# A change to a kernel

A Trainium2 kernel in raw Bass. Each change is traced through the code before it is run; then its result is given, and at the end why.

## The inputs

From the reference program:

~~~python
kernel_name = 'mk_flamingo_gated_d2_seqx_r8_112fb4'
~~~

The reference program's inputs, by name, type and shape:

~~~text
x: float32 [64, 64, 128]
ctx_1024: float32 [64, 64, 128]
g_xattn: float32 [2]
g_ffn: float32 [2]
L0_xattn_wq: float32 [128, 128]
L0_xattn_wk: float32 [128, 128]
L0_xattn_wv: float32 [128, 128]
L0_xattn_wo_w: float32 [128, 128]
L0_xattn_wo_b: float32 [128]
L0_ffn_gate_w: float32 [64, 128]
L0_ffn_gate_bias: float32 [64]
L0_ffn_Wg: float32 [64, 88, 128]
L0_ffn_Wu: float32 [64, 88, 128]
L0_ffn_Wd: float32 [64, 128, 88]
L0_ffn_Sg: float32 [176, 128]
L0_ffn_Su: float32 [176, 128]
L0_ffn_Sd: float32 [128, 176]
L1_xattn_W_q: float32 [128, 128]
L1_xattn_b_q: float32 [128]
L1_xattn_W_k: float32 [128, 128]
L1_xattn_b_k: float32 [128]
L1_xattn_W_v: float32 [128, 128]
L1_xattn_b_v: float32 [128]
L1_xattn_W_o: float32 [128, 128]
L1_xattn_b_o: float32 [128]
L1_ffn_Wg: float32 [128, 8]
L1_ffn_W1: float32 [8, 128, 512]
L1_ffn_b1: float32 [8, 512]
L1_ffn_W2: float32 [8, 512, 128]
L1_ffn_b2: float32 [8, 128]
~~~

## The kernel

This version passes the check below. Parts that the changes do not touch are left out, as marked.

~~~python
import numpy as np
from contextlib import ExitStack
import concourse.bass as bass
from concourse import mybir
ALU = mybir.AluOpType
ACT = mybir.ActivationFunctionType
AX = mybir.AxisListType
F32 = mybir.dt.float32
F32R = mybir.dt.float32r
BF16 = mybir.dt.bfloat16
P = 128
BATCH, SEQ, D = 64, 64, 128
TOK = BATCH * SEQ
HEADS, HD = 16, 8
EPS = 1e-5
MASKED = -1e30
GB = 4
GTOK = GB * SEQ
GROUPS = TOK // GTOK
LAGS = 8
STRIPS = 4
VW = 34
E0, I0, TOPK0, NG0, TOPG0 = 64, 88, 8, 8, 4
SHARED = 176
RSCALE = 2.5
# ... lines 26 to 29 left out
FTOK = 512
FGROUPS = TOK // FTOK
# ... lines 32 to 53 left out
def spread_rows(experts, rows, total):
    owner = np.arange(total) // rows
    one = (np.arange(experts)[:, None] == owner[None, :]).astype(np.float32)
    return np.concatenate([one, one])
def build(nc, A, out):
    x_dram = A["x"].rearrange("b s d -> (b s) d").rearrange("(t p) d -> p t d", p=P)
    out_dram = out.rearrange("b s d -> (b s) d").rearrange("(t p) d -> p t d", p=P)
    with ExitStack() as ctx:
        def sb(name, shape, dt=F32):
            return ctx.enter_context(nc.sbuf_tensor(name, shape, dt))
        def sem(name):
            return ctx.enter_context(nc.semaphore(name))
        bank = [ctx.enter_context(nc.psum_tensor(f"bank{i}", [P, 512], F32)) for i in range(8)]
        score = bank[0:4]
        w0, w1, w2, w3 = bank[4:8]
        x = sb("x", [P, TOK])
        xn2T = sb("xn2T", [P, TOK])
        rwT = sb("rwT", [P, TOK], F32R)
# ... lines 72 to 120 left out
        sc = sb("sc", [P, 2 * E0])
# ... lines 122 to 126 left out
        masked = sb("masked", [P, 2 * E0])
        top8 = sb("top8", [P, 2, 8])
        rest = sb("rest", [P, 2 * E0])
        wsel = sb("wsel", [P, 2 * E0])
        wsum = sb("wsum", [P, 2])
        rw = sb("rw", [P, 4 * E0])
        rwr = sb("rwr", [P, 2 * E0], F32R)
# ... lines 134 to 136 left out
        def layer_semaphores(L):
# ... lines 138 to 145 left out
            S = {name: sem(f"{name}{L}") for name in names}
# ... lines 147 to 151 left out
        block = ctx.enter_context(nc.Block())
        def first(value, n):
            return isinstance(value, int) and value == n
        held = {}
        def hold(eng, semaphore, value):
            eng.wait_ge(semaphore, value)
            if not isinstance(value, int):
                n = held.setdefault((eng.engine, semaphore.name), len(held))
                if eng.engine == mybir.EngineType.Pool:
                    eng.tensor_tensor(idle[:, n:n + 1], mhalf[:, 0:1], mhalf[:, 1:2], ALU.add)
                else:
                    eng.tensor_copy(idle[:, n:n + 1], cst[:, 0:1])
        def slots(eng, step):
            def has_group(j):
                return [0 <= j - lag < GROUPS for lag in range(LAGS)]
            for j in range(LAGS):
                step(j, j % 2, *has_group(j))
            with eng.Fori(0, (GROUPS - LAGS) // 2) as i:
                for h in range(2):
                    step(i * 2 + LAGS + h, h, *has_group(LAGS))
            for j in range(GROUPS, GROUPS + LAGS - 1):
                step(j, j % 2, *has_group(j))
        @block.sync
        def _(sp):
            sp.dma_start(cst[:], A["cst"]).then_inc(s_const, 16)
            S = layers[0]
            def small(L, S):
                pre = f"L{L}_"
                sp.dma_start(gates[:, 0:2], A["g_xattn"].rearrange("(a n) -> a n", a=1).to_broadcast([P, 2])).then_inc(S["weights"], 16)
                sp.dma_start(gates[:, 2:4], A["g_ffn"].rearrange("(a n) -> a n", a=1).to_broadcast([P, 2])).then_inc(S["weights"], 16)
                for n, s in enumerate(("q", "k")):
                    src = A[pre + "w" + s]
# ... lines 184 to 187 left out
                sp.dma_start(wr[:, 0:r.shape[1]], r).then_inc(S["weights"], 16)
                sp.dma_start(brow[:, 0, :], A[pre + "bo"].rearrange("(a n) -> a n", a=1).to_broadcast([P, P])).then_inc(S["weights"], 16)
                if L == 0:
                    sp.dma_start(brow[:, 1, 0:E0], A["L0_ffn_gate_bias"].rearrange("(a n) -> a n", a=1).to_broadcast([P, E0])).then_inc(S["weights"], 16)
                else:
                    sp.dma_start(brow[:, 1, :], A["L1_bv"].rearrange("(a n) -> a n", a=1).to_broadcast([P, P])).then_inc(S["weights"], 16)
                    sp.dma_start(bcol[:, 0:1], A["L1_bq"].rearrange("(n a) -> n a", a=1)).then_inc(S["weights"], 16)
                    sp.dma_start(bcol[:, 1:2], A["L1_bk"].rearrange("(n a) -> n a", a=1)).then_inc(S["weights"], 16)
# ... lines 196 to 207 left out
            sp.dma_start(wdn[:, 0:32 * P].rearrange("p (c d) -> p c d", d=P),
                         A["w2"].rearrange("(c p) d -> p c d", p=P)).then_inc(s_ffw, 16)
            sp.dma_start(b1[:], A["b1"]).then_inc(s_ffw, 16)
            for h in range(2):
# ... lines 212 to 215 left out
        N_SMALL = [9 * 16, 11 * 16]
        @block.tensor
        def _(pe):
            ident = cst[:, C_ID:C_ID + P]
            def attention(L):
                S = layers[L]
# ... lines 222 to 225 left out
                def step(j, par, n, f, m, v, b, c, r, k):
                    F, M, V, B, C, K = j - 1, j - 2, j - 3, j - 4, j - 5, j - 7
                    odd = 1 - par
                    def peeled(*js):
                        return isinstance(j, int) and j in js
                    def scores(u):
                        if u == 0:
                            pe.wait_ge(S["k_done"], M + 1)
                            pe.wait_ge(S["q_masked"], M + 1)
                        if not first(M, 0):
                            pe.wait_ge(S["probs"], M * 4 + (u - 3))
                        rows = slice(32 * u, 32 * u + 32)
                        for bb in range(GB):
                            for p in range(2):
                                c = (bb * 2 + p) * SEQ
                                mm = pe.matmul(score[u][:, c:c + SEQ], qm[rows, par, bb, 2 * p:2 * p + 2, :],
                                               kr[rows, par, bb * SEQ:(bb + 1) * SEQ],
                                               start=(bb == 0 and p == 0), stop=False, skip_group_check=True)
                        if L == 0:
                            mm = pe.matmul(score[u][:, :], idb[:], band[:].unsqueeze(1).to_broadcast([P, 8, 64]),
                                           start=False, stop=False, skip_group_check=True)
                        mm.then_inc(S["scores"], 1)
                    def shift(u):
                        pe.wait_ge(S["max_done"], M * 4 + (u + 1))
                        pe.matmul(score[u][:, :], idr[:], nmax[:, u, :].unsqueeze(2).to_broadcast([P, 8, 64]),
                                  start=False, stop=True, skip_group_check=True).then_inc(S["shifted"], 1)
                    def turn(u):
                        pe.wait_ge(S["probs"], V * 4 + (u + 1))
                        w = (w0, w3, w3, w3)[u]
                        if u == 0 and not (isinstance(j, int) and j - 2 >= GROUPS):
                            pe.wait_ge(S["k_read"], j - 1)
                        if u == 1 and k:
                            pe.wait_ge(S["rt_copied"], K + 1)
                        for bb in range(GB):
                            mm = pe.transpose(w[:, bb * P:(bb + 1) * P], work[:, u, bb * P:(bb + 1) * P], ident)
                        mm.then_inc(S["pt"], 1)
                    def values(u):
                        pe.wait_ge(S["pt_copied"], V * 4 + (u + 1))
                        w = w2
                        if u == 0:
                            pe.wait_ge(S["v_done" if L else "v_masked"], V + 1)
                        if not (u == 0 and first(V, 0)):
                            pe.wait_ge(S["o_done"], V * 4 + u)
                        for bb in range(GB):
                            mm = pe.matmul(w[:, bb * VW:(bb + 1) * VW], work2[:, u % 2, bb * P:(bb + 1) * P],
                                           vm[:, odd, bb, u, :], start=True, stop=True)
                        mm.then_inc(S["op"], 1)
                    def turn_x():
                        pe.wait_ge(S["xn"], F + 1)
                        if not v and not first(F, 0):
                            pe.wait_ge(S["k_read"], F)
                        for t in range(2):
                            mm = pe.transpose(w0[:, t * P:(t + 1) * P], xn[:, odd, t, :], ident)
                        mm.then_inc(S["xt"], 1)
                    def project(n, w, rhs, done):
                        for h in range(2 - L):
                            mm = pe.matmul(w[:, h * GTOK:(h + 1) * GTOK], wq[:, n, h * P:(h + 1) * P], rhs,
                                           start=True, stop=True)
                        mm.then_inc(done, 1)
                    def project_q():
                        pe.wait_ge(S["xt_copied"], F + 1)
                        project(0, w0, xnT[:, odd, :], S["qp"])
                    def project_k():
                        pe.wait_ge(S["ctx"][odd], (F - odd) * 16 + 32)
                        pe.wait_ge(S["q_read"], F + 1)
                        project(1, w0, ctxT[:, odd, :, 0, :], S["kp"])
                    def project_v():
                        if c:
                            pe.wait_ge(S["lg_read"], C + 1)
                        elif b:
                            pe.wait_ge(S["resid"], B + 1)
                        elif not first(F, 0):
                            pe.wait_ge(S["v_masked"], F)
                        for bb in range(GB):
                            mm = pe.matmul(w1[:, bb * P:(bb + 1) * P], ctxT[:, odd, bb, :, :], wv[:], start=True, stop=True)
                        mm.then_inc(S["vp"], 1)
                    def back_attn():
                        pe.wait_ge(S["o_done"], B * 4 + 4)
                        if peeled(GROUPS + 2, GROUPS + 3):
                            pe.wait_ge(S["lg_read"], C)
                        else:
                            pe.wait_ge(S["v_masked"], j - 1)
                        for bb in range(GB):
                            mm = pe.matmul(w1[:, bb * SEQ:(bb + 1) * SEQ], on[:, par, bb, :], cst[:, C_ID2:C_ID2 + 64],
                                           start=True, stop=True)
                        mm.then_inc(S["at"], 1)
                    def back_out():
                        pe.wait_ge(S["at_copied"], B + 1)
                        for t in range(2):
                            mm = pe.matmul(w1[:, t * P:(t + 1) * P], aT[:, t * P:(t + 1) * P], wo[:], start=True, stop=True)
                        mm.then_inc(S["y"], 1)
                    def back_turn():
                        pe.wait_ge(S["xn2"], C + 1)
                        if b:
                            pe.wait_ge(S["resid"], B + 1)
                        else:
                            pe.wait_ge(S["lg_read"], C)
                        for t in range(2):
                            mm = pe.transpose(w1[:, t * P:(t + 1) * P], xn2[:, t, :], ident)
                        mm.then_inc(S["x2t"], 1)
                    def back_logits():
                        pe.wait_ge(S["x2t_copied"], C + 1)
                        E = (E0, E1)[L]
                        for t in range(2):
                            mm = pe.matmul(w1[:, t * E:(t + 1) * E], ysb[:, t * P:(t + 1) * P], wr[:, 0:E], start=True, stop=True)
                        mm.then_inc(S["lg"], 1)
                    def back_weights():
                        E = (E0, E1)[L]
                        pe.wait_ge(S["route_v"], K + 1)
                        if not v:
                            pe.wait_ge(S["rt_copied"], K)
                        for t in range(2):
                            mm = pe.transpose(w3[0:2 * E, t * P:(t + 1) * P], rw[:, t * 2 * E:(t + 1) * 2 * E], ident)
                        mm.then_inc(S["rt"], 1)
                    if m: scores(0)
                    if k: back_weights()
                    if v: turn(0)
                    if b: back_attn()
                    if m: scores(1)
                    if v: values(0); turn(1)
                    if m: shift(0)
                    if b: back_out()
                    if f: turn_x()
                    if m: scores(2)
                    if v: values(1); turn(2)
                    if m: shift(1)
                    if f: project_q()
                    if c: back_turn()
                    if m: scores(3)
                    if v: values(2); turn(3)
                    if m: shift(2)
                    if f: project_k()
                    if c: back_logits()
                    if v: values(3)
                    if m: shift(3)
                    if f: project_v()
                slots(pe, step)
            def mixture(L):
                S = layers[L]
                chunks = (46, 32)[L]
                routed = (44, 32)[L]
                pe.wait_ge(s_ffw, (4 * 16, 9 * 16)[L])
                pe.wait_ge(s_sel, 16 * (L + 1))
                pe.wait_ge(S["x2_kept"], GROUPS)
                pe.wait_ge(S["rt_copied"], GROUPS)
                pe.wait_ge(S["x2t_copied"], GROUPS)
                pe.wait_ge(S["o_done"], GROUPS * 4)
                with pe.Fori(0, FGROUPS) as g:
                    k0 = g * chunks
                    toks = bass.ds(g * FTOK, FTOK)
                    def at(c):
                        return c * P if c <= routed else routed * P + (c - routed) * (SHARED // 2)
                    def down(c):
                        rows = SHARED // 2 if (L == 0 and c >= routed) else P
                        pe.wait_ge(S["hid"], k0 + (c + 1))
                        pe.matmul(bank[6][:, :], wdn[0:rows, c * P:(c + 1) * P], work2[0:rows, c % 3, :],
                                  start=(c == 0), stop=(c == chunks - 1 and L == 0), skip_group_check=True).then_inc(S["down"], 1)
                    for c in range(chunks):
                        rows = SHARED // 2 if (L == 0 and c >= routed) else P
                        if c >= 2:
                            pe.wait_ge(S["act"], k0 + (c - 1))
                            if L == 1:
                                pe.wait_ge(S["hid"], k0 + (c - 1))
                        pe.matmul(bank[c % 2][0:rows, :], wup[:, at(c):at(c) + rows], xn2T[:, toks],
                                  start=True, stop=True).then_inc(S["gate"], 1)
                        if L == 0:
                            if c >= 2:
                                pe.wait_ge(S["prod"], k0 + (c - 1))
                            pe.matmul(bank[2 + c % 2][0:rows, :], wup[:, ROWS0 + at(c):ROWS0 + at(c) + rows], xn2T[:, toks],
                                      start=True, stop=True).then_inc(S["up"], 1)
                        if c < routed:
                            if c >= 2 and L == 0:
                                pe.wait_ge(S["hid"], k0 + (c - 1))
                            lhsT = sel[:, c * P:(c + 1) * P] if L == 0 else sel1[:, (c // 4) * P:(c // 4 + 1) * P]
                            pe.matmul(bank[4 + c % 2][:, :], lhsT, rwT[0:lhsT.shape[0], toks],
                                      start=True, stop=True).then_inc(S["spread"], 1)
                        if c >= 2:
                            down(c - 2)
                    down(chunks - 2)
                    down(chunks - 1)
                    if L:
                        pe.matmul(bank[6][:, :], b2[:], rwT[0:2 * E1, toks].bitcast(F32), start=False, stop=True,
                                  skip_group_check=True).then_inc(S["down"], 1)
                    pe.wait_ge(S["y_copied"], g + 1)
                    for t in range(4):
                        mm = pe.transpose(bank[7][:, t * P:(t + 1) * P], ysb[:, t * P:(t + 1) * P], cst[:, C_ID:C_ID + P])
                    mm.then_inc(S["yt"], 1)
                    pe.wait_ge(S["x_done"], g + 1)
            for L in range(2):
# ... lines 415 to 417 left out
        def _(act):
            for L in range(2):
                S = layers[L]
                E = (E0, E1)[L]
# ... lines 422 to 424 left out
                def step(j, par, n, f, m, v, b, c, r, k):
                    F, M, V, B, C, K = j - 1, j - 2, j - 3, j - 4, j - 5, j - 7
                    odd = 1 - par
                    def load_context():
                        if not (first(j, 0) or first(j, 1)):
                            act.wait_ge(S["vp"], j - 1)
                        src = A["ctxT"][:, bass.ds(j * GTOK, GTOK)].rearrange("d (b s) -> d b s", s=SEQ)
                        for u in range(2):
                            act.dma_start(ctxT[:, par, :, u, :], src).then_inc(S["ctx"][par], 16)
                    def copy_turned(u):
                        act.wait_ge(S["pt"], V * 4 + (u + 1))
                        act.activation(work2[:, u % 2, :], (w0, w3, w3, w3)[u][:, :], ACT.Copy).then_inc(S["pt_copied"], 1)
                    def exps(u):
                        act.wait_ge(S["shifted"], M * 4 + (u + 1))
                        act.activation(work[:, u, :], score[u][:, :], ACT.Exp, scale=scale).then_inc(S["probs"], 1)
                    def keep_weights():
                        act.wait_ge(S["rt"], K + 1)
                        act.activation(rwT[0:2 * E, bass.ds(K * GTOK, GTOK)], w3[0:2 * E, 0:GTOK], ACT.Copy).then_inc(S["rt_copied"], 1)
                    def copy_attn():
                        act.wait_ge(S["at"], B + 1)
                        act.activation(aT[:], w1[:, 0:GTOK], ACT.Copy).then_inc(S["at_copied"], 1)
                    def copy_xn():
                        act.wait_ge(S["xt"], F + 1)
                        act.activation(xnT[:, odd, :], w0[:, 0:GTOK], ACT.Copy).then_inc(S["xt_copied"], 1)
                    def copy_xn2():
                        if isinstance(C, int) and C > 0:
                            act.wait_ge(S["x2_kept"], C)
                        act.wait_ge(S["x2t"], C + 1)
                        act.activation(ysb[:, 0:GTOK], w1[:, 0:GTOK], ACT.Copy).then_inc(S["x2t_copied"], 1)
                    def mask_queries():
                        if L == 0:
                            act.wait_ge(S["q_roped"], F + 1)
                        else:
                            act.wait_ge(S["qp"], F + 1)
                            if first(F, 0):
                                act.wait_ge(S["prep"], 1)
                        for h in range(4):
                            if L == 0:
                                a = act.activation(qm[:, odd, :, h, :], qr[:].rearrange("p (b s) -> p b s", s=SEQ), ACT.Copy,
                                                   scale=cst[:, C_HM + h:C_HM + h + 1])
                            else:
                                a = act.activation(qm[:, odd, :, h, :], w0[:, 0:GTOK].rearrange("p (b s) -> p b s", s=SEQ), ACT.Identity,
                                                   bias=bq4[:, h:h + 1], scale=cst[:, C_HM + h:C_HM + h + 1])
                        a.then_inc(S["q_masked"], 1)
                    def read_logits():
                        if L == 1 and not first(C, 0):
                            act.wait_ge(S["p2v"], C)
                        act.wait_ge(S["lg"], C + 1)
                        if L == 0:
                            act.activation(sg[:], w1[:, 0:2 * E0], ACT.Exp, scale=-1.0).then_inc(S["lg_read"], 1)
                        else:
                            act.activation(sg[:, 0:2 * E1], w1[:, 0:2 * E1], ACT.Copy).then_inc(S["lg_read"], 1)
                    def keep_xn2():
                        act.wait_ge(S["x2t_copied"], C + 1)
                        act.activation(xn2T[:, bass.ds(C * GTOK, GTOK)], ysb[:, 0:GTOK], ACT.Copy).then_inc(S["x2_kept"], 1)
                    if n: load_context()
                    if k: keep_weights()
                    if v: copy_turned(0)
                    if b: copy_attn()
                    if v: copy_turned(1)
                    if m: exps(0)
                    if f: copy_xn()
                    if v: copy_turned(2)
                    if m: exps(1)
                    if f and L == 1: mask_queries()
                    if c: copy_xn2()
                    if v: copy_turned(3)
                    if m: exps(2)
                    if c: read_logits(); keep_xn2()
                    if f and L == 0: mask_queries()
                    if m: exps(3)
                    if c and L == 1:
                        act.wait_ge(S["v2a"], C + 1)
                        act.activation(sc[:, 0:2 * E1], choice[:, 0:2 * E1], ACT.Exp).then_inc(S["a2v"], 1)
                slots(act, step)
                chunks = (46, 32)[L]
                routed = (44, 32)[L]
                with act.Fori(0, FGROUPS) as g:
                    for c in range(chunks):
                        rows = SHARED // 2 if (L == 0 and c >= routed) else P
                        act.wait_ge(S["gate"], g * chunks + (c + 1))
                        if c >= 2:
                            act.wait_ge(S["hid"] if L else S["prod"], g * chunks + (c - 1))
                        if L == 0:
                            act.activation(work[0:rows, c % 2, :], bank[c % 2][0:rows, :], ACT.Silu).then_inc(S["act"], 1)
                        else:
                            act.activation(work[:, c % 2, :], bank[c % 2][:, :], ACT.Gelu_apprx_tanh,
                                           bias=b1[:, c:c + 1]).then_inc(S["act"], 1)
                    act.wait_ge(S["down"], (g + 1) * (chunks + L))
                    act.activation(ysb[:], bank[6][:, :], ACT.Copy).then_inc(S["y_copied"], 1)
        @block.vector
        def _(dve):
# ... lines 517 to 521 left out
            dve.tensor_copy(vm[:, :, :, :, 32:34].rearrange("p a b s c -> p (a b s) c"),
                            cst[:, C_JM:C_JM + 2].unsqueeze(1).to_broadcast([P, 2 * GB * STRIPS, 2])).then_inc(s_ones, 1)
            for L in range(2):
                S = layers[L]
                E = (E0, E1)[L]
                dve.wait_ge(S["tanh"], 1)
                dve.tensor_scalar(gbo[:], brow[:, 0, :], gates[:, L:L + 1], None, ALU.mult)
                if L:
                    dve.tensor_tensor(bvm[:].rearrange("p (s c) -> p s c", c=32), brow[:, 1, :].rearrange("p (s c) -> p s c", c=32),
                                      cst[:, C_VM:C_VM + 32].unsqueeze(1).to_broadcast([P, 4, 32]), ALU.mult)
                dve.tensor_scalar(bq4[:], cst[:, C_HM:C_HM + 4], bcol[:, 0:1] if L else 0.0, None, ALU.mult).then_inc(S["prep"], 1)
                def step(j, par, n, f, m, v, b, c, r, k):
                    F, M, V, B, C, R = j - 1, j - 2, j - 3, j - 4, j - 5, j - 6
                    odd = 1 - par
                    def norm_stats():
                        for t in range(2):
                            a = dve.bn_stats(st[:, par, t, :], x[:, bass.ds(j * GTOK + t * P, P)])
                        a.then_inc(S["stats"], 1)
                        hold(dve, S["stats"], j + 1)
                        for t in range(2):
                            a = dve.bn_aggr(mv[:, par, t, :], st[:, par, t, :])
                        a.then_inc(S["varp"], 1)
                    def norm_apply():
                        dve.wait_ge(S["rstd"], j * 2 + 2)
                        for t in range(2):
                            a = dve.tensor_scalar(xn[:, par, t, :], x[:, bass.ds(j * GTOK + t * P, P)],
                                                  mv[:, par, t, 0:1], rs[:, par, t:t + 1], ALU.subtract, ALU.mult)
                        a.then_inc(S["xn"], 1)
                    def max_rows(u):
                        dve.wait_ge(S["scores"], M * 4 + (u + 1))
                        dve.tensor_reduce(nmax[:, u, :], score[u][:].rearrange("p (a k) -> p a k", k=SEQ), AX.X, ALU.max,
                                          negate=True).then_inc(S["max_done"], 1)
                    def outs(u):
                        w = w2
                        dve.wait_ge(S["op"], V * 4 + (u + 1))
                        o = w[:, 0:GB * VW].rearrange("p (b c) -> p b c", c=VW)
                        dve.reciprocal(rden[:, odd, :, :], o[:, :, 32:34]).then_inc(S["rden"], 1)
                        dve.wait_ge(S["rden"], V * 4 + (u + 1))
                        dve.tensor_tensor(rdm[:, odd, :, :, :], rden[:, odd, :, :].unsqueeze(3).to_broadcast([P, GB, 2, 2]),
                                          cst[:, C_JM:C_JM + 2].unsqueeze(1).unsqueeze(1).to_broadcast([P, GB, 2, 2]),
                                          ALU.mult).then_inc(S["rdm"], 1)
                        dve.wait_ge(S["rdm"], V * 4 + (u + 1))
                        dve.tensor_tensor(on[:, odd, :, 32 * u:32 * u + 32].rearrange("p b (h d) -> p b h d", d=HD),
                                          o[:, :, 0:32].rearrange("p b (h d) -> p b h d", d=HD),
                                          rdm[:, odd, :, :, :].rearrange("p b q r -> p b (q r)").unsqueeze(3).to_broadcast([P, GB, 4, HD]),
                                          ALU.mult).then_inc(S["o_done"], 1)
                    def rotate(n, w, ready, read):
                        dve.wait_ge(ready, F + 1)
                        if n == 0:
                            if not first(F, 0):
                                dve.wait_ge(S["q_roped"], F)
                        else:
                            if not first(F, 0):
                                dve.wait_ge(S["k_done"], F)
                        for h in range(2):
                            a = dve.tensor_tensor(rope[:, 2 * n + h, :].rearrange("p (b s) -> p b s", s=SEQ),
                                                  w[:, h * GTOK:(h + 1) * GTOK].rearrange("p (b s) -> p b s", s=SEQ),
                                                  cst[:, C_COS + 64 * h:C_COS + 64 * h + 64].unsqueeze(1).to_broadcast([P, GB, 64]),
                                                  ALU.mult)
                        a.then_inc(read, 1)
                    def mask_values():
                        dve.wait_ge(S["vp"], F + 1)
                        dve.tensor_tensor(vm[:, odd, :, :, 0:32],
                                          w1[:].rearrange("p (b s c) -> p b s c", b=GB, c=32),
                                          cst[:, C_VM:C_VM + 32].unsqueeze(1).unsqueeze(1).to_broadcast([P, GB, 4, 32]),
                                          ALU.mult).then_inc(S["v_masked"], 1)
                    def residual():
                        dve.wait_ge(S["y"], B + 1)
                        dve.wait_ge(S["xb"], B + 1)
                        xs = x[:, bass.ds(B * GTOK, GTOK)]
                        dve.scalar_tensor_tensor(xs, w1[:, 0:GTOK], gates[:, L:L + 1], xb[:, par, :], ALU.mult, ALU.add).then_inc(S["resid"], 1)
                        hold(dve, S["resid"], B + 1)
                        for t in range(2):
                            a = dve.bn_stats(st2[:, t, :], x[:, bass.ds(B * GTOK + t * P, P)])
                        a.then_inc(S["stats2"], 1)
                        hold(dve, S["stats2"], B + 1)
                        for t in range(2):
                            a = dve.bn_aggr(mv2[:, par, t, :], st2[:, t, :])
                        a.then_inc(S["varp2"], 1)
                    def norm2_apply():
                        dve.wait_ge(S["rstd2"], C * 2 + 2)
                        for t in range(2):
                            a = dve.tensor_scalar(xn2[:, t, :], x[:, bass.ds(C * GTOK + t * P, P)],
                                                  mv2[:, odd, t, 0:1], rs2[:, odd, t:t + 1], ALU.subtract, ALU.mult)
                        a.then_inc(S["xn2"], 1)
                    def route_scores():
                        dve.wait_ge(S["lg_read"], C + 1)
                        dve.tensor_scalar(sc[:], sg[:], 1.0, None, ALU.add).then_inc(S["v2a"], 1)
                        dve.wait_ge(S["v2a"], C * 3 + 1)
                        dve.reciprocal(sc[:], sc[:]).then_inc(S["v2a"], 1)
                        dve.wait_ge(S["v2a"], C * 3 + 2)
                        dve.tensor_tensor(choice[:].rearrange("p (t e) -> p t e", e=E0), sc[:].rearrange("p (t e) -> p t e", e=E0),
                                          brow[:, 1, 0:E0].unsqueeze(1).to_broadcast([P, 2, E0]), ALU.add).then_inc(S["v2a"], 1)
                        hold(dve, S["v2a"], C * 3 + 3)
                        for g in range(16):
                            a = dve.max(gtop[:, g, :], choice[:, g * 8:(g + 1) * 8])
                        a.then_inc(S["v2p"], 1)
                    def route_logits():
                        lg = sg[:, 0:2 * E1].rearrange("p (t e) -> p t e", e=E1)
                        dve.wait_ge(S["lg_read"], C + 1)
                        dve.tensor_reduce(top8[:, 0, 0:2], lg, AX.X, ALU.max).then_inc(S["v2p"], 1)
                        dve.wait_ge(S["v2p"], C + 1)
                        dve.tensor_tensor(choice[:, 0:2 * E1].rearrange("p (t e) -> p t e", e=E1), lg,
                                          top8[:, 0, 0:2].unsqueeze(2).to_broadcast([P, 2, E1]), ALU.subtract).then_inc(S["v2a"], 1)
                    def route_weights():
                        steps = (10, 5)[L]
                        n = [0]
                        def link(ins):
                            n[0] += 1
                            ins.then_inc(S["chain"], 1)
                            hold(dve, S["chain"], R * steps + n[0])
                        ws = wsel[:, 0:2 * E]
                        wt = ws.rearrange("p (t e) -> p t e", e=E)
                        parts = rw[:, 0:4 * E].rearrange("p (t a e) -> p t a e", t=2, a=2)
                        kept = rwr[:, 0:2 * E]
                        hold(dve, S["p2v"], R + 1)
                        if not first(R, 0):
                            hold(dve, S["rt"], R)
                        if L == 0:
                            for t in range(2):
                                ch = masked[:, t * E:(t + 1) * E]
                                link(dve.max(top8[:, t, :], ch))
                                link(dve.match_replace(rest[:, t * E:(t + 1) * E], top8[:, t, :], ch, MASKED))
                            link(dve.scalar_tensor_tensor(ws, rest[:], MASKED * 0.5, sc[:], ALU.is_lt, ALU.mult))
                        else:
                            dve.wait_ge(S["a2v"], R + 1)
                            link(dve.tensor_tensor(ws, sc[:, 0:2 * E], masked[:, 0:2 * E], ALU.mult))
                        link(dve.tensor_reduce(wsum[:], wt, AX.X, ALU.add))
                        if L == 0:
                            link(dve.tensor_scalar(wsum[:], wsum[:], 1e-20, None, ALU.add))
                        link(dve.reciprocal(wsum[:], wsum[:]))
                        link(dve.scalar_tensor_tensor(wt, wt, (RSCALE, 1.0)[L], wsum[:].unsqueeze(2).to_broadcast([P, 2, E]),
                                                      ALU.mult, ALU.mult))
                        link(dve.tensor_copy(kept, ws))
                        dve.tensor_copy(parts[:, :, 0, :], kept.bitcast(F32).rearrange("p (t e) -> p t e", e=E))
                        dve.tensor_tensor(parts[:, :, 1, :], wt, kept.bitcast(F32).rearrange("p (t e) -> p t e", e=E),
                                          ALU.subtract).then_inc(S["route_v"], 1)
                        assert n[0] == steps, n[0]
                    def bias_keys():
                        dve.wait_ge(S["kp"], F + 1)
                        dve.tensor_scalar(kr[:, odd, :], w0[:, 0:GTOK], bcol[:, 1:2], None, ALU.add).then_inc(S["k_done"], 1)
                    if c: norm2_apply()
                    if m: max_rows(0)
                    if n: norm_stats()
                    if m: max_rows(1)
                    if v: outs(0)
                    if b: residual()
                    if m: max_rows(2)
                    if v: outs(1)
                    if f and L == 0: rotate(0, w0, S["qp"], S["q_read"])
                    if m: max_rows(3)
                    if v: outs(2)
                    if f and L == 0: rotate(1, w0, S["kp"], S["k_read"])
                    if f and L == 1: bias_keys()
                    if v: outs(3)
                    if f: mask_values()
                    if n: norm_apply()
                    if r: route_weights()
                    if c and L == 0: route_scores()
                    if c and L == 1: route_logits()
                slots(dve, step)
                chunks = (46, 32)[L]
                routed = (44, 32)[L]
                dve.wait_ge(S["pt_copied"], GROUPS * 4)
                with dve.Fori(0, FGROUPS) as g:
                    k0 = g * chunks
                    def weigh(c):
                        if L == 0:
                            dve.wait_ge(S["prod"], k0 + (c + 1))
                        else:
                            dve.wait_ge(S["act"], k0 + (c + 1))
                        dve.wait_ge(S["spread"], g * routed + (c + 1))
                        if c >= 3:
                            dve.wait_ge(S["down"], g * (chunks + L) + (c - 2))
                        src = work[:, 2 + c % 2, :] if L == 0 else work[:, c % 2, :]
                        dve.tensor_tensor(work2[:, c % 3, :], src, bank[4 + c % 2][:, :], ALU.mult).then_inc(S["hid"], 1)
                    for c in range(chunks):
                        if L == 0:
# ... lines 700 to 702 left out
                            dve.tensor_tensor(work[0:rows, 2 + c % 2, :], work[0:rows, c % 2, :], bank[2 + c % 2][0:rows, :],
                                              ALU.mult).then_inc(S["prod"], 1)
                            if c >= routed:
                                dve.wait_ge(S["prod"], k0 + (c + 1))
# ... lines 707 to 711 left out
                    xs = x[:, bass.ds(g * FTOK, FTOK)]
                    dve.scalar_tensor_tensor(xs, bank[7][:, :], gates[:, 2 + L:3 + L], xs, ALU.mult, ALU.add).then_inc(S["x_done"], 1)
                dve.wait_ge(S["x_done"], FGROUPS)
        @block.gpsimd
        def _(pool):
# ... lines 717 to 719 left out
            for L in range(2):
                S = layers[L]
# ... lines 722 to 724 left out
                def step(j, par, n, f, m, v, b, c, r, k):
                    F, V, B, R = j - 1, j - 3, j - 4, j - 6
                    odd = 1 - par
                    def add_bias():
                        if not (first(V, 0) or first(V, 1)):
                            pool.wait_ge(S["resid"], V - 1)
                        pool.tensor_tensor(xb[:, odd, :].rearrange("p (t d) -> p t d", d=P),
                                           x[:, bass.ds(V * GTOK, GTOK)].rearrange("p (t d) -> p t d", d=P),
                                           gbo[:].unsqueeze(1).to_broadcast([P, 2, P]), ALU.add).then_inc(S["xb"], 1)
                    def deviation(varp, rstd, group, var, plus, inverse):
                        hold(pool, varp, group + 1)
                        pool.tensor_scalar(plus, var, EPS, None, ALU.add).then_inc(rstd, 1)
                        pool.wait_ge(rstd, group * 2 + 1)
                        pool.tensor_tensor(inverse, plus, mhalf[:], ALU.pow).then_inc(rstd, 1)
                    def rope_queries():
                        pool.wait_ge(S["q_read"], F + 1)
                        if not first(F, 0):
                            pool.wait_ge(S["q_masked"], F)
                        pool.tensor_tensor(qr[:], rope[:, 0, :], rope[:, 1, :], ALU.add).then_inc(S["q_roped"], 1)
                    def rope_keys():
                        pool.wait_ge(S["k_read"], F + 1)
                        pool.tensor_tensor(kr[:, odd, :], rope[:, 2, :], rope[:, 3, :], ALU.add).then_inc(S["k_done"], 1)
                    def bias_values():
                        pool.wait_ge(S["v_masked"], F + 1)
                        vals = vm[:, odd, :, :, 0:32]
                        pool.tensor_tensor(vals, vals, bvm[:].rearrange("p (s c) -> p s c", c=32).unsqueeze(1).to_broadcast([P, GB, 4, 32]),
                                           ALU.add).then_inc(S["v_done"], 1)
                    if r and L == 0:
                        pool.wait_ge(S["v2p"], R + 1)
# ... lines 754 to 761 left out
                    if f and L == 1: bias_values()
                def ranks(link, val):
                    for t in range(2):
                        vj = val[:, t * 8:t * 8 + 8].unsqueeze(1).to_broadcast([P, 8, 8])
# ... lines 766 to 779 left out
                def route0(B):
                    n = [0]
                    def link(ins):
                        n[0] += 1
                        ins.then_inc(S["route_p"], 1)
                        hold(pool, S["route_p"], B * 14 + n[0])
                    link(pool.tensor_tensor(gsum[:], gtop[:, :, 0], gtop[:, :, 1], ALU.add))
# ... lines 787 to 790 left out
                    pool.tensor_tensor(masked[:].rearrange("p (g e) -> p g e", e=8), choice[:].rearrange("p (g e) -> p g e", e=8),
                                       rank[:].unsqueeze(2).to_broadcast([P, 16, 8]), ALU.mult).then_inc(S["p2v"], 1)
                    assert n[0] == 14, n[0]
                def route1(B):
                    n = [0]
                    def link(ins):
                        n[0] += 1
                        ins.then_inc(S["route_p"], 1)
                        hold(pool, S["route_p"], B * 12 + n[0])
                    ranks(link, sg)
                    if not first(B, 0):
                        hold(pool, S["route_v"], B)
                    pool.tensor_scalar(masked[:, 0:16], rank[:], 2.0, None, ALU.is_lt).then_inc(S["p2v"], 1)
                    assert n[0] == 12, n[0]
                slots(pool, step)
def kernel(**inputs):
    import concourse.bacc as _bacc
    from concourse.bass_utils import run_bass_kernel_spmd as _run
    I = {k: np.asarray(v) for k, v in inputs.items()}
# ... lines 810 to 832 left out
    for name, v in a.items():
        v = np.ascontiguousarray(v)
        arrays[f"in_{name}"] = v
        args[name] = nc.dram_tensor(f"in_{name}", v.shape, mybir.dt.from_np(v.dtype), kind="ExternalInput").ap()
    out = nc.dram_tensor("out_0", (BATCH, SEQ, D), F32, kind="ExternalOutput").ap()
# ... lines 838 to 841 left out
~~~

## The check

Each version is built for the chip and then run in the instruction-level simulator with its race detector on. The run must end, and the outputs must be finite and agree with the reference within bounds. A version can fail by a data race, a semaphore race, a deadlock, NaN or inf, wrong values, a read of memory that it has not written, or a refusal by the build. The simulator fills memory that was never written with NaN and refuses most reads of bytes that still belong to an earlier tile.

## Change 1, to the kernel above

~~~diff
--- before.py
+++ after.py
@@ -254,8 +254,6 @@
                         w = (w0, w3, w3, w3)[u]
                         if u == 0 and not (isinstance(j, int) and j - 2 >= GROUPS):
                             pe.wait_ge(S["k_read"], j - 1)
-                        if u == 1 and k:
-                            pe.wait_ge(S["rt_copied"], K + 1)
                         for bb in range(GB):
                             mm = pe.transpose(w[:, bb * P:(bb + 1) * P], work[:, u, bb * P:(bb + 1) * P], ident)
                         mm.then_inc(S["pt"], 1)
@@ -332,13 +330,12 @@
                     def back_weights():
                         E = (E0, E1)[L]
                         pe.wait_ge(S["route_v"], K + 1)
-                        if not v:
+                        if not first(K, 0):
                             pe.wait_ge(S["rt_copied"], K)
                         for t in range(2):
-                            mm = pe.transpose(w3[0:2 * E, t * P:(t + 1) * P], rw[:, t * 2 * E:(t + 1) * 2 * E], ident)
+                            mm = pe.transpose(w2[0:2 * E, GTOK + t * P:GTOK + (t + 1) * P], rw[:, t * 2 * E:(t + 1) * 2 * E], ident)
                         mm.then_inc(S["rt"], 1)
                     if m: scores(0)
-                    if k: back_weights()
                     if v: turn(0)
                     if b: back_attn()
                     if m: scores(1)
@@ -350,6 +347,7 @@
                     if v: values(1); turn(2)
                     if m: shift(1)
                     if f: project_q()
+                    if k: back_weights()
                     if c: back_turn()
                     if m: scores(3)
                     if v: values(2); turn(3)
@@ -439,7 +437,7 @@
                         act.activation(work[:, u, :], score[u][:, :], ACT.Exp, scale=scale).then_inc(S["probs"], 1)
                     def keep_weights():
                         act.wait_ge(S["rt"], K + 1)
-                        act.activation(rwT[0:2 * E, bass.ds(K * GTOK, GTOK)], w3[0:2 * E, 0:GTOK], ACT.Copy).then_inc(S["rt_copied"], 1)
+                        act.activation(rwT[0:2 * E, bass.ds(K * GTOK, GTOK)], w2[0:2 * E, GTOK:2 * GTOK], ACT.Copy).then_inc(S["rt_copied"], 1)
                     def copy_attn():
                         act.wait_ge(S["at"], B + 1)
                         act.activation(aT[:], w1[:, 0:GTOK], ACT.Copy).then_inc(S["at_copied"], 1)
@@ -478,7 +476,6 @@
                         act.wait_ge(S["x2t_copied"], C + 1)
                         act.activation(xn2T[:, bass.ds(C * GTOK, GTOK)], ysb[:, 0:GTOK], ACT.Copy).then_inc(S["x2_kept"], 1)
                     if n: load_context()
-                    if k: keep_weights()
                     if v: copy_turned(0)
                     if b: copy_attn()
                     if v: copy_turned(1)
@@ -487,6 +484,7 @@
                     if v: copy_turned(2)
                     if m: exps(1)
                     if f and L == 1: mask_queries()
+                    if k: keep_weights()
                     if c: copy_xn2()
                     if v: copy_turned(3)
                     if m: exps(2)
@@ -604,59 +602,74 @@
                             a = dve.tensor_scalar(xn2[:, t, :], x[:, bass.ds(C * GTOK + t * P, P)],
                                                   mv2[:, odd, t, 0:1], rs2[:, odd, t:t + 1], ALU.subtract, ALU.mult)
                         a.then_inc(S["xn2"], 1)
-                    def route_scores():
+                    def score_one():
                         dve.wait_ge(S["lg_read"], C + 1)
                         dve.tensor_scalar(sc[:], sg[:], 1.0, None, ALU.add).then_inc(S["v2a"], 1)
+                    def score_two():
                         dve.wait_ge(S["v2a"], C * 3 + 1)
                         dve.reciprocal(sc[:], sc[:]).then_inc(S["v2a"], 1)
+                    def score_three():
                         dve.wait_ge(S["v2a"], C * 3 + 2)
                         dve.tensor_tensor(choice[:].rearrange("p (t e) -> p t e", e=E0), sc[:].rearrange("p (t e) -> p t e", e=E0),
                                           brow[:, 1, 0:E0].unsqueeze(1).to_broadcast([P, 2, E0]), ALU.add).then_inc(S["v2a"], 1)
+                    def score_four():
                         hold(dve, S["v2a"], C * 3 + 3)
                         for g in range(16):
                             a = dve.max(gtop[:, g, :], choice[:, g * 8:(g + 1) * 8])
                         a.then_inc(S["v2p"], 1)
-                    def route_logits():
+                    def score_logits():
                         lg = sg[:, 0:2 * E1].rearrange("p (t e) -> p t e", e=E1)
                         dve.wait_ge(S["lg_read"], C + 1)
                         dve.tensor_reduce(top8[:, 0, 0:2], lg, AX.X, ALU.max).then_inc(S["v2p"], 1)
                         dve.wait_ge(S["v2p"], C + 1)
                         dve.tensor_tensor(choice[:, 0:2 * E1].rearrange("p (t e) -> p t e", e=E1), lg,
                                           top8[:, 0, 0:2].unsqueeze(2).to_broadcast([P, 2, E1]), ALU.subtract).then_inc(S["v2a"], 1)
-                    def route_weights():
-                        steps = (10, 5)[L]
-                        n = [0]
-                        def link(ins):
-                            n[0] += 1
-                            ins.then_inc(S["chain"], 1)
-                            hold(dve, S["chain"], R * steps + n[0])
-                        ws = wsel[:, 0:2 * E]
-                        wt = ws.rearrange("p (t e) -> p t e", e=E)
+                    ws = wsel[:, 0:2 * E]
+                    wt = ws.rearrange("p (t e) -> p t e", e=E)
+                    kept = rwr[:, 0:2 * E]
+                    links = (9, 5)[L]
+                    def pick_one():
+                        hold(dve, S["p2v"], R + 1)
+                        for t in range(2):
+                            a = dve.max(top8[:, t, :], masked[:, t * E:(t + 1) * E])
+                        a.then_inc(S["chain"], 1)
+                    def pick_two():
+                        hold(dve, S["chain"], R * links + 1)
+                        for t in range(2):
+                            a = dve.match_replace(rest[:, t * E:(t + 1) * E], top8[:, t, :], masked[:, t * E:(t + 1) * E], MASKED)
+                        a.then_inc(S["chain"], 1)
+                    def pick_three():
+                        dve.wait_ge(S["chain"], R * links + 2)
+                        dve.scalar_tensor_tensor(ws, rest[:], MASKED * 0.5, sc[:], ALU.is_lt, ALU.mult).then_inc(S["chain"], 1)
+                    def pick_best_two():
+                        dve.wait_ge(S["a2v"], R + 1)
+                        dve.wait_ge(S["p2v"], R + 1)
+                        dve.tensor_tensor(ws, sc[:, 0:2 * E], masked[:, 0:2 * E], ALU.mult).then_inc(S["chain"], 1)
+                    def weigh_one():
+                        dve.wait_ge(S["chain"], R * links + links - 4 - (L == 0))
+                        dve.tensor_reduce(wsum[:], wt, AX.X, ALU.add).then_inc(S["chain"], 1)
+                    def weigh_two():
+                        if L == 0:
+                            dve.wait_ge(S["chain"], R * links + links - 4)
+                            dve.tensor_scalar(wsum[:], wsum[:], 1e-20, None, ALU.add).then_inc(S["chain"], 1)
+                    def weigh_three():
+                        dve.wait_ge(S["chain"], R * links + links - 3)
+                        dve.reciprocal(wsum[:], wsum[:]).then_inc(S["chain"], 1)
+                    def weigh_four():
+                        hold(dve, S["chain"], R * links + links - 2)
+                        dve.scalar_tensor_tensor(wt, wt, (RSCALE, 1.0)[L], wsum[:].unsqueeze(2).to_broadcast([P, 2, E]),
+                                                 ALU.mult, ALU.mult).then_inc(S["chain"], 1)
+                    def weigh_five():
+                        dve.wait_ge(S["chain"], R * links + links - 1)
+                        dve.tensor_copy(kept, ws).then_inc(S["chain"], 1)
+                    def weigh_six():
                         parts = rw[:, 0:4 * E].rearrange("p (t a e) -> p t a e", t=2, a=2)
-                        kept = rwr[:, 0:2 * E]
-                        hold(dve, S["p2v"], R + 1)
+                        dve.wait_ge(S["chain"], R * links + links)
                         if not first(R, 0):
-                            hold(dve, S["rt"], R)
-                        if L == 0:
-                            for t in range(2):
-                                ch = masked[:, t * E:(t + 1) * E]
-                                link(dve.max(top8[:, t, :], ch))
-                                link(dve.match_replace(rest[:, t * E:(t + 1) * E], top8[:, t, :], ch, MASKED))
-                            link(dve.scalar_tensor_tensor(ws, rest[:], MASKED * 0.5, sc[:], ALU.is_lt, ALU.mult))
-                        else:
-                            dve.wait_ge(S["a2v"], R + 1)
-                            link(dve.tensor_tensor(ws, sc[:, 0:2 * E], masked[:, 0:2 * E], ALU.mult))
-                        link(dve.tensor_reduce(wsum[:], wt, AX.X, ALU.add))
-                        if L == 0:
-                            link(dve.tensor_scalar(wsum[:], wsum[:], 1e-20, None, ALU.add))
-                        link(dve.reciprocal(wsum[:], wsum[:]))
-                        link(dve.scalar_tensor_tensor(wt, wt, (RSCALE, 1.0)[L], wsum[:].unsqueeze(2).to_broadcast([P, 2, E]),
-                                                      ALU.mult, ALU.mult))
-                        link(dve.tensor_copy(kept, ws))
+                            dve.wait_ge(S["rt"], R)
                         dve.tensor_copy(parts[:, :, 0, :], kept.bitcast(F32).rearrange("p (t e) -> p t e", e=E))
                         dve.tensor_tensor(parts[:, :, 1, :], wt, kept.bitcast(F32).rearrange("p (t e) -> p t e", e=E),
                                           ALU.subtract).then_inc(S["route_v"], 1)
-                        assert n[0] == steps, n[0]
                     def bias_keys():
                         dve.wait_ge(S["kp"], F + 1)
                         dve.tensor_scalar(kr[:, odd, :], w0[:, 0:GTOK], bcol[:, 1:2], None, ALU.add).then_inc(S["k_done"], 1)
@@ -668,17 +681,29 @@
                     if b: residual()
                     if m: max_rows(2)
                     if v: outs(1)
+                    if r and L == 0: pick_one()
                     if f and L == 0: rotate(0, w0, S["qp"], S["q_read"])
+                    if r and L == 0: pick_two()
                     if m: max_rows(3)
+                    if r and L == 0: pick_three()
+                    if r and L == 1: pick_best_two()
                     if v: outs(2)
+                    if r: weigh_one()
                     if f and L == 0: rotate(1, w0, S["kp"], S["k_read"])
                     if f and L == 1: bias_keys()
+                    if r: weigh_two()
+                    if c and L == 0: score_one()
+                    if c and L == 1: score_logits()
+                    if r: weigh_three()
                     if v: outs(3)
+                    if r: weigh_four()
+                    if c and L == 0: score_two()
+                    if r: weigh_five()
                     if f: mask_values()
+                    if r: weigh_six()
+                    if c and L == 0: score_three()
                     if n: norm_apply()
-                    if r: route_weights()
-                    if c and L == 0: route_scores()
-                    if c and L == 1: route_logits()
+                    if c and L == 0: score_four()
                 slots(dve, step)
                 chunks = (46, 32)[L]
                 routed = (44, 32)[L]
~~~

### Trace

1. Hunks in order.
- PE `turn(1)`: drops the wait `rt_copied >= K + 1`.
- PE `back_weights`: the target moves from `w3[.., 0:256]` (bank 7) to `w2[.., 256:512]` (bank 6). The wait `rt_copied >= K` now holds for every K but a literal 0. The call moves after `project_q()`.
- ACT `keep_weights`: reads `w2[0:2E, 256:512]`, and its call moves after `mask_queries` for L == 1, before `copy_xn2`.
- DVE `route_scores` is cut into `score_one` to `score_four`, and `route_logits` is renamed `score_logits`.
- DVE `route_weights` is cut into `pick_*` and `weigh_*`. `chain` is now counted with `links = (9, 5)[L]` in place of `steps = (10, 5)[L]`, and the assert is gone.
- The DVE step body interleaves these pieces with `max_rows`, `outs`, `rotate`, `mask_values` and `norm_apply`.

2. Bank 7 without the `turn(1)` wait. After the change `w3` is used in attention only by `turn(1..3)` and `copy_turned(1..3)`. `turn(2)` follows `values(1)`, which waits `pt_copied >= V*4+2`, and `turn(3)` follows `values(2)`, which waits `V*4+3`. For `turn(1)` of the next group, `values(3)` of the group before has waited `V*4+4`. The removed wait guarded only the routing tenant, which has left, so bank 7 is settled.

3. Bank 6 with a new tenant. `values(u)` writes columns 0 to 4*34 = 136, and the transposes write 256 to 512, so the bytes are disjoint. The transposes do not accumulate and each value matmul has `start=True`, so cleared written-bits harm no sum.
Is the bank itself serialised between engines? In `step`, PE issues `values(1)`, `turn(2)`, `shift(1)`, `project_q`, `back_weights`. The waits of the last are `route_v >= K+1` and `rt_copied >= K`. Neither names `o_done >= V*4+2`, while `outs(1)` on DVE reads `w2[:, 0:136]` after `op >= V*4+2`. For L = 0 at j = 7, `project_q` waits only for `xt_copied`. PE writing bank 6 and DVE reading bank 6 on the same quadrants can therefore overlap. The PSUM page of the Trainium skill says such a pair raises a collision even at disjoint columns. ACT `keep_weights` against `values(2)`, which waits `pt_copied >= V*4+3` and `o_done >= V*4+2`, is likewise unordered. This is a possible bank conflict, first reachable at j = 7, since `k` means K = j-7 >= 0.

4. Score pieces at L = 0, first trip j = 5, C = 0. `score_one` waits `lg_read >= 1` and now stands before `outs(3)`. Does `lg_read` need `outs(3)`? `back_logits` is issued on PE before `values(3)`. Ahead of it, `values(2)` needs `o_done` from `outs(1)`, and `project_k` needs `q_read` from `rotate(0)`; both stand earlier on DVE. ACT reaches `read_logits` after `exps(2)`, whose `shift(2)` needs `max_rows(2)`, also earlier. There is no cycle. `v2a` then goes 1, 2, 3 with waits 1, 2, 3 for C*3+1, +2, +3. The j = 5 step completes.

5. `sc`, `choice` and `gtop` across groups. At j = 6, `score_one` overwrites `sc` for C = 1 after `pick_three` has read it for R = 0, and `weigh_one`'s wait on `chain` stands between. `score_three` and `score_four` overwrite `choice` and `gtop` after `pick_one` has taken `p2v >= R+1`, raised by Pool's last `route0` instruction. Those reads come first.

6. The `chain` count at L = 0, by hand. Increments per group: `pick_one` one (only the second `max` carries `a.then_inc`), `pick_two` one, `pick_three` one, `weigh_one` one, `weigh_two` one, `weigh_three` one, `weigh_four` one, `weigh_five` one. The total is 8. The old code had 4 in the pair loop plus 6, matching 10; merging each pair into one increment removes two, giving 8, whereas `links` is 9.

7. The waits with R = 0, j = 6, `links` = 9.
- `pick_one`: `p2v >= 1`. Pool waits for `v2p >= 1`, raised at j = 5, then runs `route0(0)`. `chain` becomes 1.
- `pick_two`: `chain >= 0*9+1 = 1`, met; `chain` becomes 2.
- `pick_three`: `chain >= 2`, met; `chain` becomes 3.
- `weigh_one`: `dve.wait_ge(S["chain"], R * links + links - 4 - (L == 0))` asks for 0 + 9 - 4 - 1 = 4.
`chain` holds 3. The next printed increment is that of `weigh_one` itself, behind the wait.

8. Could another engine supply the fourth increment? Every printed `then_inc(S["chain"], ...)` is on DVE, in these pieces. The old code waited after each of its own increments for exactly R*10 + n, consistent with DVE alone. Part of Pool's `step` is left out (lines 754 to 761), but it is unchanged and no printed line there touches `chain`. `layer_semaphores` gives each layer its own semaphores; its name list is left out.

9. L = 1 for comparison: `pick_best_two` makes 1 and `weigh_one` waits 5-4-0 = 1. `weigh_two` does nothing, `weigh_three` waits 2, `weigh_four` 3, `weigh_five` 4, `weigh_six` 5. Increments total 5, so that layer balances. It is never reached.

10. What stops after DVE parks in `weigh_one` at j = 6: `rotate(1)` never raises `k_read`, `outs(3)` never raises `o_done`, and `weigh_six` never raises `route_v`. PE at j = 7 cannot pass `turn(0)`, which waits `k_read >= 6` when only 5 have been raised. `back_weights` of K = 0 stands behind it, so the bank 6 overlap of step 3 is never executed.

11. Weighing. The bank 6 sharing is a possible conflict from j = 7 on. The `chain` wait is short by one on every schedule at j = 6 and comes first. The forecast is a hang on DVE's wait for `chain >= 4` in layer 0, with the other engines queued behind it.

Verdict before the run: it deadlocks (chance of passing: 2 in 100).

### Result

The version deadlocked.

~~~text
DeadlockException: Deadlock detected!
simulate(): machine quiescent with 26 timeline(s) still parked — deadlock:
  core 0 I-3730: parked on SemWait { wait: SyncWait { sync_type: semaphore, id: 131, ant_name: Some("pt0"), wait_mode: sem_ge_imm, wait_value: Some(17), wait_reg: None }, receive_overhead_ns: 8 }
  core 0 I-5241: parked on SemWait { wait: SyncWait { sync_type: semaphore, id: 159, ant_name: Some("chain0"), wait_mode: sem_ge_imm, wait_value: Some(4), wait_reg: None }, receive_overhead_ns: 7 }
  core 0 I-656: parked on SemWait { wait: SyncWait { sync_type: semaphore, id: 123, ant_name: Some("k_done0"), wait_mode: sem_ge_imm, wait_value: Some(6), wait_reg: None }, receive_overhead_ns: 12 }
[cut]
~~~

## Trying a fix

Steps 6 and 7 found it: `chain0` parked at 4 is `weigh_one`, with `links` 9 against eight increments. `pt0` at 17 is ACT's `copy_turned(0)`; `k_done0` at 6 fits PE's `scores(0)`, ahead of step 10's `turn(0)`. The list is cut. Layer 0 needs 8.

~~~diff
--- before.py
+++ after.py
@@ -628,5 +628,5 @@
                     wt = ws.rearrange("p (t e) -> p t e", e=E)
                     kept = rwr[:, 0:2 * E]
-                    links = (9, 5)[L]
+                    links = (8, 5)[L]
                     def pick_one():
                         hold(dve, S["p2v"], R + 1)
~~~

With 8, the layer 0 waits from `weigh_one` to `weigh_six` become 3, 4, 5, 6, 7 and 8, each equal to the increments already made, and the next group starts at 8. Layer 1 keeps 5. The run now first reaches bank 6 shared by `back_weights` and `values`: the bytes are disjoint, so a byte-based race check should accept it, but a bank-based one would not. Left-out Pool lines are a smaller risk. Chance of passing: 80 in 100.

The patched version failed with a data race.

~~~text
PsumBankConflict: PSUM bank conflict (core 0): DVE READ(bank6) and the earlier PE WRITE(bank6) both use PSUM bank 6, partitions 0-31, and nothing orders them: the earlier instruction is PE instruction #475 and engine DVE is only synchronized with PE instructions through #466. Two engines may not access one 2048-byte PSUM bank within the same 32-partition quadrant at the same time, reads included and whether or not their bytes overlap (here partitions 0-127 on PE and 0-127 on DVE): the bank is one single-ported RAM per partition and the hardware does not arbitrate. On trn2 the NEFF runs to completion and NRT reports TRAINIUM_NC_ERROR_TYPE_PSUM_COLLISION (NRT_EXEC_COMPLETED_WITH_ERR, code 1004), a colliding read can return corrupted data and a colliding Activation or DVE write is mostly dropped; measured for every pairing of a PE write, an Activation read or write and a DVE read or write in one block, clean across quadrants and across banks. Order the two with a semaphore wait, or put them on different banks. (neuron-cc's scheduler fences such pairs, in a pass concourse does not run; T
~~~

### A second try, on top of the first

The first fault is gone; the bank sharing that step 3 suspected now shows. DVE's clock ends at PE #466, and PE's write is #475. After `values(1)`, layer 0 issues four `turn(2)` transposes, one `shift(1)`, two `project_q` matmuls and two `back_weights` transposes: nine, which fits `outs(1)` reading bank 6 against `back_weights`. Moving `back_weights` to `w2` set it off; disjoint columns do not help. PE must wait for `o_done` at V*4+2 before `back_weights`. The same slip stands between ACT's `keep_weights` and PE's `values(2)`, which needs `rt_copied` at K+1; its `op` then orders DVE's `outs(2)` behind that read too. Without `v`, `back_attn` has already seen every `o_done`. Putting both waits on PE, at the two changes of tenant, keeps the moved calls. The message is cut.

~~~diff
--- before.py
+++ after.py
@@ -260,4 +260,6 @@
                     def values(u):
                         pe.wait_ge(S["pt_copied"], V * 4 + (u + 1))
+                        if u == 2 and k:
+                            pe.wait_ge(S["rt_copied"], K + 1)
                         w = w2
                         if u == 0:
@@ -331,4 +333,6 @@
                         E = (E0, E1)[L]
                         pe.wait_ge(S["route_v"], K + 1)
+                        if v:
+                            pe.wait_ge(S["o_done"], V * 4 + 2)
                         if not first(K, 0):
                             pe.wait_ge(S["rt_copied"], K)
~~~

Bank 6 then passes in turn from `outs(1)` to `back_weights`, `keep_weights` and `values(2)`. No cycle appears: `outs(1)` needs only PE work issued before `back_weights`, and ACT reaches `keep_weights` through `copy_turned(2)`, `exps(1)` and, in layer 1, `mask_queries`, whose PE producers all come before `values(2)`. What remains is a fault in layer 1 or in left-out Pool lines, not yet reached by a run. Chance of passing: 86 in 100.

The patched version passed the check.

The run confirms both repairs together; no run tested `o_done` or `rt_copied` alone, and the patched version was not run on a chip. It cures both faults: `back_weights` waits for `outs(1)`, and `values(2)` for `keep_weights`. "PE must wait for `o_done`" is too strict: the message accepts any semaphore wait that orders the two, or different banks. The forecasts' doubt about left-out Pool lines met no failure.

## Why change 1 failed

Two rules decide the case. The first comes from the code: a `wait_ge` ends only if enough increments arrive. Before the change `link` protected the chain: it counted each increment as it made it, and `assert n[0] == steps` checked the total. On a chip an unmet wait would hang too: the debugging page of the Trainium skill lists unsatisfiable semaphore waits as a cause of hangs (not run).

The second comes from the PSUM page of the Trainium skill: two engines must not use one bank in the same quadrants at the same time, whichever columns they touch. Before the change, bank 6 had one tenant in attention, and `values` waited for `o_done` of the previous strip. Bank 7 changed tenant behind `pt_copied` in one direction and the `rt_copied` wait of `turn(1)` in the other. The change moved the tenant and removed that wait without giving bank 6 an order of the same kind.

The trace in hindsight. The verdict was right, and steps 6 and 7 decided it.

The first result settles step 8's doubt about left-out lines: nothing else raised `chain0` to 4. Step 3's bank 6 conflict was real; it showed as soon as the count was mended. The run named only the DVE pair. The pair of `keep_weights` and `values(2)` rests on the code, and the patched version orders both.

To carry over. When a chain of semaphore increments is split or merged, recount the increments per group in each layer against the stride constant, and check the first wait derived from its end against the increments issued before it. When a PSUM tenant moves to another bank, check that a wait, new or already there, orders any two engines' accesses to that bank in the same quadrants, even for disjoint columns.
